# Normalised convolutions, per-image token attention and a routed expert output

A Trainium2 kernel in raw Bass, and a series of changes to it. Each change is traced through the code, then its result is given.

The kernel runs three phases, `prepare`, `attend` and `finish`, over 16 images of 32 channels, with the order between engines written by hand as semaphore counts. `prepare` takes four images per group in five steps: the tensor engine convolves and correlates the new group while it turns keys and computes queries for the previous one, the scalar engine empties PSUM, the vector engine does normalisation and additions, and GpSimd forms and stores residuals. `attend` keeps three slots of `KS`, `US`, `UH` and `V`, finds score maxima some pairs ahead of the score pass, and sends the maxima back by DMA as an extra row. In both phases a PSUM bank or buffer slot is reused after waits that let its last reader finish first. `finish` turns the stored sums into the routed expert output.

## The inputs

The reference program's inputs, by name, type and shape:

~~~text
x: float32 [16, 32, 56, 56]
L0_conv_w2: float32 [32, 32, 1, 3]
L0_conv_p6w: float32 [1, 32, 7, 1]
L0_conv_w7: float32 [32, 1, 1, 5]
L0_conv_w8: float32 [32, 1, 5, 5]
L0_conv_p9w: float32 [1, 1, 7, 32]
L1_attn_Wq: float32 [32, 32]
L1_attn_bq: float32 [32]
L1_attn_Wk: float32 [32, 32]
L1_attn_bk: float32 [32]
L1_attn_Wv: float32 [32, 32]
L1_attn_bv: float32 [32]
L1_ffn_router_w: float32 [32, 8]
L1_ffn_router_b: float32 [8]
L1_ffn_expert_w: float32 [8, 32, 32]
L1_ffn_expert_b: float32 [8, 32]
~~~

## The kernel

This version passes the check below. Parts that the changes do not touch are left out, as marked.

~~~python
import math
from contextlib import ExitStack
from typing import NamedTuple
import numpy as np
import concourse.bass as bass
from concourse import mybir
F32 = mybir.dt.float32
F16 = mybir.dt.float16
ALU = mybir.AluOpType
ACT = mybir.ActivationFunctionType
AX = mybir.AxisListType
N, C, H, W = 16, 32, 56, 56
P = 128
G = P // C
NG = N // G
T = H * W
TILE = 448
NT = T // TILE
TR = TILE // W
NC = -(-T // P)
LAST = T - (NC - 1) * P
NP = NC // 2
JC = NP + 1
TQ = JC * P
E = 8
GN_EPS, LN_EPS = 1e-5, 1e-5
XW, XTOP, XLEFT = W + 6, 4, 6
XLEN = (H + 2 * XTOP) * XW + 12
XS_LEN = XLEN - 2 * (G - 1)
YW, YTOP, YLEFT = W + 4, 3, 2
YLEN = (H + 2 * YTOP) * YW + 8
YS_LEN = (H + YTOP) * YW + 4
GR = 2 * XW
ORDER_0, ORDER = 15, 51
ORDER_F = 29
# ... lines 36 to 66 left out
def build_program(nc, x, wts, out):
    def scratch(name, shape, dt):
        return nc.dram_tensor(name, shape, dt, kind="Internal").ap()
# ... lines 70 to 83 left out
WZ = E * C + E
FI_LOADS = 3 + 6 * G
def finish_tensors(nc, ctx):
    def sb(name, shape, dt=F32):
        return ctx.enter_context(nc.sbuf_tensor("fi_" + name, shape, dt))
    def sem(name):
        return ctx.enter_context(nc.semaphore("fi_" + name))
# ... lines 91 to 94 left out
def prepare(nc, x, wts, scr):
    with ExitStack() as ctx:
        def sb(name, shape, dt=F32):
            return ctx.enter_context(nc.sbuf_tensor("sb_" + name, shape, dt))
        def ps(name, shape, dt=F32):
            return ctx.enter_context(nc.psum_tensor(name, shape, dt))
        def sem(name):
            return ctx.enter_context(nc.semaphore(name))
# ... lines 103 to 122 left out
        TT = sb("TT", [P, 2, 4 * G, P])
        stacks = sb("stacks", [P, G * XS_LEN])
        XS = stacks[:].rearrange("p (n l) -> p n l", n=G)
        stacks2 = sb("stacks2", [P, G * YS_LEN])
        T2S = stacks2[:].rearrange("p (n l) -> p n l", n=G)
        XI = T2[:, 0:T]
        YS_CUT = 23 * YW
        TM = stacks2[:, YS_CUT:YS_CUT + 2 * NC * C].rearrange("p (n k c) -> p n k c", n=2, k=NC)
# ... lines 131 to 135 left out
        TK, XH = sb("TK", [P, 2, NC, C]), sb("XH", [P, 2 * JC * C])
# ... lines 137 to 139 left out
        XH_LEN = 2 * JC * C
# ... lines 141 to 169 left out
        def image(name, r):
            return scr[name][bass.ds(r, 1)].rearrange("a p f -> (a p) f")
        NW = 14
        KSETS, QSETS, QTILE = 2, 4, TQ // 4
        TSETS = G * NT + NT
        HALVES = (range(0, 3), range(3, NT))
        XS_CUT = 32 * XW
        STRIPS = 16 * G * G
        HG = G // 2
        STRIP_ORDER = [p for k in range(G) for j in range(HG) for p in ((j, (HG + j + k) % G), (HG + j, (j + k) % G))]
        def steps(step):
            for g in range(NG + 1):
                step(g, g < NG, g >= 1, g + 1 < NG)
        def turned_set(n, h, k):
            return G * len(HALVES[0]) * h + n * len(HALVES[h]) + k - HALVES[h][0]
        def xrows(ap, row, col, rows=TR):
            a = row * XW + col
            return ap[..., a:a + rows * XW].rearrange("p (r w) -> p r w", w=XW)[:, :, 0:W]
# ... lines 188 to 191 left out
        def _(sp):
            def load(g):
                sp.dma_start(XI, x_g[bass.ds(g, 1)].rearrange("a p t -> (a p) t")).then_inc(x_in, 16)
# ... lines 195 to 219 left out
            def store_keys(m, n, z):
                r = m * G + n
                sp.wait_ge(ks_ready, (r + 1) * KSETS)
                sp.dma_start(image("ks", r), z.KS).then_inc(ks_out, 16)
            def store_queries(m, n, z):
                r = m * G + n
                sp.wait_ge(u_ready, (r + 1) * QSETS)
                sp.dma_start(image("us", r), z.US).then_inc(us_out, 16)
            def store_stacks(m, n, z):
                store_keys(m, n, z)
# ... lines 230 to 268 left out
        def _(pe):
            def conv3(g, i):
                if i in (0, 3):
                    pe.wait_ge(xs_in[i // 3], (g + 1) * STRIPS)
                if i >= 2:
                    pe.wait_ge(t2_ready, g * NT + i - 1)
                for j in range(2):
                    for n in range(G):
                        last = nc.tensor.matmul(psA[C * n:C * n + C, i % 2, 0:TILE], lhs2[:, j, :],
                                                xrows(XS[:, n], XTOP + TR * i, XLEFT - 1 + j),
                                                start=(j == 0), stop=(j == 1))
                last.then_inc(conv3_full, 1)
            def turn_stack(g, n, h):
                for k in HALVES[h]:
                    u = turned_set(n, h, k)
                    if u >= 2:
                        pe.wait_ge(t_free, g * TSETS + u - 1)
                    for q in range(G):
                        a = (XTOP + 2 * (G * k + q)) * XW
                        last = nc.tensor.transpose(psT[0:GR, u % 2, q * P:(q + 1) * P], XS[:, n, a:a + GR], ident[:])
                    last.then_inc(t_full, 1)
            def correlate(g, n, h):
                place = (h * G + n) % 2
                pe.wait_ge(t_free, g * TSETS + turned_set(n, h, HALVES[h][-1]) + 1)
                for i in range(G * len(HALVES[h])):
                    q = i % G
                    last = nc.tensor.matmul(psG[C * q:C * q + C, n * P:(n + 1) * P], TT[0:GR, place, i, 0:C],
                                            TT[0:GR, place, i, :], start=(h == 0 and n == 0 and i < G),
                                            stop=(h == 1 and n == G - 1 and i >= G * (len(HALVES[h]) - 1)))
                    if i == G * len(HALVES[h]) - 1:
                        last.then_inc(gram_done, 1)
            def conv5(g, i, taps=range(7), beside=()):
                if i >= 2 and taps[0] == 0:
                    pe.wait_ge(x1_ready, g * NT + i - 1)
                for j in taps:
                    if j == 5 and i in (0, 2):
                        pe.wait_ge(t2s_in[i // 2], (g + 1) * STRIPS)
                    for n in range(G):
                        o = psA[C * n:C * n + C, (NT + i) % 2, 0:TILE]
                        if j < 5:
                            w, v = lhs8[:, j, :], xrows(XS[:, n], TR * i + 2 * j, 2)
                        else:
                            w, v = lhs10[:, j - 5, n, :], yrows(T2S[:, n], TR * i + YTOP * (6 - j), YLEFT)
                        last = nc.tensor.matmul(o, w, v, start=(j == 0), stop=(j == 6))
                    if j == 6:
                        last.then_inc(conv5_full, 1)
                    if j - taps[0] < len(beside):
                        part, *args = beside[j - taps[0]]
                        part(*args)
            def mix(g):
                for i in range(2):
                    pe.wait_ge(gram_out, g * 2 + i + 1)
                    nc.tensor.matmul(psT[:, i], adder[:], (gsb, gT)[i][:], start=True, stop=True).then_inc(gram_sum, 1)
            def turn_output(g):
                pe.wait_ge(x1_ready, g * NT + NT)
                for k in range(NT):
                    u = G * NT + k
                    pe.wait_ge(t_free, g * TSETS + u - 1)
                    for q in range(min(G, NC - G * k)):
                        a = (G * k + q) * P
                        last = nc.tensor.transpose(psT[:, u % 2, q * P:(q + 1) * P], X1[:, a:a + P], ident[:])
                    last.then_inc(t_full, 1)
            def turn_keys(m, n, s, z):
                r = m * G + n
                if s == 0:
                    pe.wait_ge(y16_ready, r + 1)
                    if r >= 1:
                        pe.wait_ge(u_ready, r * QSETS)
                o = psQ[:, s % 3].bitcast(F16)
                for q in range(min(8, JC - 8 * s)):
# ... lines 339 to 341 left out
            def queries(m, n, i, z):
# ... lines 343 to 345 left out
                elif i == 3:
                    pe.wait_ge(u_ready, r * QSETS + 1)
                o, k = psQ[:, (KSETS + i) % 3, 0:QTILE], z.KS[:, i * QTILE:(i + 1) * QTILE]
                nc.tensor.matmul(o, mhi[:], k, start=True, stop=False)
                nc.tensor.matmul(o, mlo[:], k, start=False, stop=True).then_inc(q_full, 1)
            def step(g, new, old, more):
                m = g - 1
                def keys_of(n):
                    return [(turn_keys, m, n, s, first[n]) for s in range(KSETS)] if old else []
                def queries_of(n):
                    return [(queries, m, n, i, first[n]) for i in range(QSETS)] if old else []
                def run(parts):
                    for part, *args in parts:
                        part(*args)
# ... lines 360 to 364 left out
                            queries(m, n, i, own[n])
                    return
                for i in range(3):
                    conv3(g, i)
                turn_stack(g, 0, 0)
                turn_stack(g, 1, 0)
                correlate(g, 0, 0)
                turn_stack(g, 2, 0)
                correlate(g, 1, 0)
                turn_stack(g, 3, 0)
                correlate(g, 2, 0)
                run(keys_of(0))
                correlate(g, 3, 0)
                for i in range(3, NT):
                    conv3(g, i)
                    run(queries_of(0)[i - 3:i - 2])
                turn_stack(g, 0, 1)
                turn_stack(g, 1, 1)
                correlate(g, 0, 1)
                turn_stack(g, 2, 1)
                correlate(g, 1, 1)
                run(keys_of(1))
                turn_stack(g, 3, 1)
                correlate(g, 2, 1)
                run(queries_of(1)[0:2])
                correlate(g, 3, 1)
                run(queries_of(1)[2:4])
                pe.wait_ge(t2_ready, g * NT + NT)
                conv5(g, 0, range(0, 2))
                mix(g)
                conv5(g, 0, range(2, 5))
                conv5(g, 1, range(0, 5))
                pe.wait_ge(lhs10_ready, g + 1)
                for i in range(2):
                    conv5(g, i, range(5, 7))
                between = {2: keys_of(2), 3: queries_of(2)}
                for i in range(2, NT - 1):
                    conv5(g, i, beside=between.get(i, ()))
                conv5(g, NT - 1, range(0, 4))
                conv5(g, NT - 1, range(4, 7), keys_of(3))
                run(queries_of(3))
                turn_output(g)
            pe.wait_ge(w_dve, 1)
            nc.tensor.matmul(psG[:, 0:P], wqkT4[:, 0], wqkT4[:, 1], start=True, stop=True).then_inc(w_pe, 1)
            pe.wait_ge(w_dve, 2)
            steps(step)
        @block.scalar
        def _(act):
            def to_t2(g, i):
                act.wait_ge(conv3_full, g * NT + i + 1)
                nc.scalar.activation(yrows(T2[:], YTOP + TR * i, YLEFT),
                                     psA[:, i % 2, 0:TILE].rearrange("p (r w) -> p r w", w=W),
                                     ACT.Copy).then_inc(t2_ready, 1)
            def turned(g, n, h, part=slice(None)):
                place = (h * G + n) % 2
                if h * G + n >= 2:
                    act.wait_ge(gram_done, g * 2 * G + h * G + n - 1)
                for k in HALVES[h][part]:
                    u = turned_set(n, h, k)
                    a = G * (k - HALVES[h][0])
                    act.wait_ge(t_full, g * TSETS + u + 1)
                    nc.scalar.activation(TT[0:GR, place, a:a + G, :], psT[0:GR, u % 2].rearrange("p (q s) -> p q s", q=G),
                                         ACT.Copy).then_inc(t_free, 1)
            def squares(m, n, z):
                if n >= 1 and z is first[n]:
                    act.wait_ge(ks_out, m * G * 16 + n * 16)
                act.wait_ge(tm_cen, m * G + n + 1)
                nc.scalar.activation(z.SQ, z.XH, ACT.Square).then_inc(tm_sq, 1)
            def deviations(m, n):
                act.wait_ge(tm_var, m * G + n + 1)
                nc.scalar.activation(lrs[:], lvar[:], ACT.Sqrt).then_inc(tm_std, 1)
            def high_parts(m, n, z):
                r = m * G + n
                if r >= 1:
                    act.wait_ge(k_full, r * KSETS)
                act.wait_ge(xh_ready, r + 1)
                nc.scalar.activation(z.Y[:, :, :, 0, :], z.XR, ACT.Copy).then_inc(y_high, 1)
            def keys(m, n, z):
                for s in range(KSETS):
                    a = 8 * s * P
                    w = min(8 * P, TQ - a)
                    act.wait_ge(k_full, (m * G + n) * KSETS + s + 1)
                    nc.scalar.activation(z.KS[:, a:a + w], psQ[:, s % 3].bitcast(F16)[:, 0:w], ACT.Copy).then_inc(ks_ready, 1)
            def query_high(m, n, tiles, z):
                if n >= 1 and z is first[n]:
                    act.wait_ge(us_out, m * G * 16 + n * 16)
                for i in tiles:
                    act.wait_ge(q_full, (m * G + n) * QSETS + i + 1)
                    nc.scalar.activation(z.US[:, i * QTILE:(i + 1) * QTILE], psQ[:, (KSETS + i) % 3, 0:QTILE],
                                         ACT.Copy).then_inc(u_hi, 1)
            def step(g, new, old, more):
# ... lines 456 to 475 left out
                if old:
                    squares(m, 0, first[0])
                turned(g, 0, 0)
                if old:
                    deviations(m, 0)
                turned(g, 1, 0)
                if old:
                    high_parts(m, 0, first[0])
                turned(g, 2, 0)
                turned(g, 3, 0)
                if old:
                    keys(m, 0, first[0])
                for i in range(3, NT):
                    to_t2(g, i)
                    if old:
                        query_high(m, 0, (i - 3,), first[0])
                turned(g, 0, 1, slice(0, 2))
                if old:
                    squares(m, 1, first[1])
                turned(g, 0, 1, slice(2, None))
                turned(g, 1, 1, slice(0, 2))
                if old:
                    deviations(m, 1)
                turned(g, 1, 1, slice(2, None))
                if old:
                    high_parts(m, 1, first[1])
                turned(g, 2, 1)
                if old:
                    keys(m, 1, first[1])
                turned(g, 3, 1)
                if old:
                    query_high(m, 1, range(QSETS), first[1])
                    squares(m, 2, first[2])
                    deviations(m, 2)
                    high_parts(m, 2, first[2])
                    keys(m, 2, first[2])
                    query_high(m, 2, range(QSETS), first[2])
                if more:
                    act.wait_ge(stat_var, g + 2)
                    nc.scalar.activation(rs[:], var[:], ACT.Sqrt).then_inc(stat_std, 1)
                if old:
                    squares(m, 3, first[3])
                    deviations(m, 3)
                    high_parts(m, 3, first[3])
                    keys(m, 3, first[3])
                    query_high(m, 3, range(QSETS), first[3])
                    act.wait_ge(res_out, m * G * 16 + G * 16)
                act.wait_ge(conv5_full, g * NT + NT)
                for k in range(NT):
                    u = G * NT + k
                    q = min(G, NC - G * k)
                    act.wait_ge(t_full, g * TSETS + u + 1)
                    v = psT[:, u % 2, 0:q * P].rearrange("p (q n c) -> p n q c", n=G, c=C)
# ... lines 529 to 536 left out
        @block.gpsimd
        def _(pool):
            def store_tokens(m, n, z, more):
                r = m * G + n
                pool.wait_ge(res_ready, r + 1)
                pool.dma_start(image("res", r), z.TK.rearrange("p k c -> p (k c)")).then_inc(res_out, 16)
                pool.wait_ge(val_ready, r + 1)
                pool.dma_start(image("val", r), z.XH.rearrange("p k c -> p (k c)")).then_inc(val_out, 16)
                if n < 2 and more:
                    if n == 0:
                        pool.wait_ge(tok_out, m * 16 + 16)
                    pool.wait_ge(res_out, m * G * 16 + (n + 1) * 16)
                    pool.dma_start(TK[:, n].rearrange("p k c -> p (k c)"), image("tokens", r + 2)).then_inc(tk_in, 16)
            def step(g, new, old, more):
                if old:
                    for n in range(G):
                        pool.wait_ge(xh_ready, (g - 1) * G + n + 1)
                        z = first[n] if new else own[n]
                        nc.gpsimd.tensor_tensor(z.TK, z.TK, z.XH, ALU.add).then_inc(res_ready, 1)
                        store_tokens(g - 1, n, z, new)
            steps(step)
        @block.vector
        def _(dve):
# ... lines 560 to 565 left out
            def settled():
                dve.wait_ge(order, base[0] + done[0])
# ... lines 568 to 606 left out
            def statistics(g):
                dve.wait_ge(x_in, g * 16 + 16)
                for i in range(NT):
                    last = nc.vector.bn_stats(stats[:, i, :], XI[:, i * TILE:(i + 1) * TILE])
                link(last)
                nc.vector.memset(tmp1[:], 0.0)
                link(nc.vector.bn_aggr(mv[:], stats[:].rearrange("p a b -> p (a b)")))
                nc.vector.tensor_scalar(var[:], mv[:, 1:2], GN_EPS, None, ALU.add).then_inc(stat_var, 1)
            def normalise(g):
                dve.wait_ge(stat_std, g + 1)
                link(nc.vector.reciprocal(rs[:], rs[:]))
                newton_rsqrt(link, nc.vector, rs[:], var[:], tmp1[:])
                nc.vector.tensor_scalar(xrows(Xp[:], XTOP, XLEFT, H), xi3, mv[:, 0:1], rs[:],
                                        ALU.subtract, ALU.mult).then_inc(xp_ready, 1)
# ... lines 621 to 624 left out
            def per_token(a):
                return a[:].unsqueeze(2).broadcast_to([P, NC, C])
            def centre(m, n, z):
                if n < 2 or z is not first[n]:
                    dve.wait_ge(t_free, m * TSETS + TSETS)
                else:
                    dve.wait_ge(tk_in, m * 2 * 16 + (n - 1) * 16)
                link(nc.vector.tensor_reduce(lsum[:], z.TK, AX.X, ALU.add))
                link(nc.vector.tensor_scalar(lsum[:], lsum[:], 1.0 / C, None, ALU.mult))
                if n >= 1 and z is first[n]:
                    dve.wait_ge(val_out, m * G * 16 + n * 16)
                nc.vector.tensor_tensor(z.XH, z.TK, per_token(lsum), ALU.subtract).then_inc(tm_cen, 1)
            def scale(m, n, z):
                r = m * G + n
                dve.wait_ge(tm_sq, r + 1)
                link(nc.vector.tensor_reduce(lvar[:], z.SQ, AX.X, ALU.add))
                nc.vector.tensor_scalar(lvar[:], lvar[:], 1.0 / C, LN_EPS, ALU.mult, ALU.add).then_inc(tm_var, 1)
                dve.wait_ge(tm_std, r + 1)
                link(nc.vector.reciprocal(lrs[:], lrs[:]))
                newton_rsqrt(link, nc.vector, lrs[:], lvar[:], ltmp[:])
                nc.vector.tensor_tensor(z.XH, z.XH, per_token(lrs), ALU.mult).then_inc(xh_ready, 1)
            def low_parts(m, n, z):
                r = m * G + n
                dve.wait_ge(xh_ready, r + 1)
                dve.wait_ge(y_high, r + 1)
                link(nc.vector.tensor_tensor(z.Y[:, :, :, 1, :], z.XR, z.Y[:, :, :, 0, :], ALU.subtract))
                nc.vector.memset(z.Y16.rearrange("p (a c) -> p a c", c=C)[:, :, 0:1], 1.0).then_inc(y16_ready, 1)
                dve.wait_ge(res_ready, r + 1)
                nc.vector.memset(z.XH[:, :, 0:1], 1.0).then_inc(val_ready, 1)
            def query_low(m, n, z, tiles=range(QSETS)):
                for i in tiles:
                    dve.wait_ge(u_hi, (m * G + n) * QSETS + i + 1)
                    v = z.US[P // 2:P, i * QTILE:(i + 1) * QTILE]
                    nc.vector.tensor_tensor(v, psQ[P // 2:P, (KSETS + i) % 3, 0:QTILE], v, ALU.subtract).then_inc(u_ready, 1)
            def taps_row(rows):
                dve.wait_ge(x1_ready, added[0])
                for i in rows:
                    last = nc.vector.scalar_tensor_tensor(out=x3, in0=yrows(T2[:], YTOP, i, H), scalar=w7e[:, i:i + 1],
                                                          in1=x3, op0=ALU.mult, op1=ALU.add)
                    if i < 4:
                        link(last)
                    else:
                        last.then_inc(taps_done, 1)
            def mixing(g):
                dve.wait_ge(gram_done, g * 2 * G + 2 * G)
                nc.vector.tensor_copy(gsb[:], psG[:]).then_inc(gram_out, 1)
                dve.wait_ge(gram_out, g * 2 + 1)
                nc.vector.transpose(gT[:], gsb[:]).then_inc(gram_out, 1)
            def new_weights(g):
                dve.wait_ge(gram_sum, g * 2 + 2)
                for s in range(G):
                    for i, t in ((0, s), (1, G - 1 - s)):
                        if i == 0 or s < G - 1:
                            v = psT[C * s:C * s + C, 1 - i].rearrange("p (n s c) -> p s n c", n=G, s=G)[:, t]
                            last = nc.vector.tensor_tensor(lhs10[C * s:C * s + C, i], v, p69[C * s:C * s + C, i].unsqueeze(
                                1).broadcast_to([C, G, C]), ALU.mult)
                last.then_inc(lhs10_ready, 1)
            def step(g, new, old, more):
# ... lines 683 to 685 left out
                done[0] = 0
                def add(tiles):
                    for i in tiles:
                        dve.wait_ge(conv5_full, g * NT + i + 1)
                        v = X1[:, i * TILE:(i + 1) * TILE]
                        nc.vector.tensor_tensor(v, psA[:, (NT + i) % 2, 0:TILE], v, ALU.add).then_inc(x1_ready, 1)
                        added[0] += 1
                if old and not new:
# ... lines 694 to 703 left out
                if new:
# ... lines 705 to 707 left out
                    nc.vector.scalar_tensor_tensor(out=x3, in0=xrows(Xp[:], 0, 10, H), scalar=w8e[:, 0:1], in1=xi3,
                                                   op0=ALU.mult, op1=ALU.add).then_inc(xi_used, 1)
                    dve.wait_ge(xi_used, g + 1)
                    inside, end = YTOP * YW + YLEFT, (YTOP + H - 1) * YW + YLEFT + W
# ... lines 712 to 726 left out
                else:
                    taps5((1, 2, 3, 4))
                dve.wait_ge(t2_ready, g * NT + NT)
                taps_row((0,))
                if old:
                    scale(m, 1, z)
                    taps_row((1,))
                    low_parts(m, 1, z)
                    taps_row((2,))
                mixing(g)
                if old:
                    query_low(m, 1, z)
                    z = first[2]
                    centre(m, 2, z)
                new_weights(g)
                if old:
                    scale(m, 2, z)
                else:
                    taps_row((1, 2))
                add((0,))
                if old:
                    low_parts(m, 2, z)
                add((1,))
                taps_row((3, 4))
                dve.wait_ge(taps_done, g + 1)
                add((2,))
                if old:
                    query_low(m, 2, z)
                add((3,))
                if more:
                    statistics(g + 1)
                if old:
                    z = first[3]
                    centre(m, 3, z)
                if more:
                    normalise(g + 1)
                add((4,))
                if old:
                    scale(m, 3, z)
                add((5,))
                if old:
                    low_parts(m, 3, z)
                add((6,))
                if old:
                    query_low(m, 3, z)
                if old:
                    dve.wait_ge(val_out, m * G * 16 + G * 16)
                if more:
                    assert done[0] == (ORDER if old else ORDER_0), done[0]
            statistics(0)
            normalise(0)
            base[0] = done[0]
            FIRST = done[0] + ORDER_0
            steps(step)
def attend(nc, wts, scr, fin):
    with ExitStack() as ctx:
        def sb(name, shape, dt=F32):
            return ctx.enter_context(nc.sbuf_tensor("at_" + name, shape, dt))
        def ps(name, shape, dt=F32):
            return ctx.enter_context(nc.psum_tensor("at_" + name, shape, dt))
        def sem(name):
            return ctx.enter_context(nc.semaphore("at_" + name))
        B = 3
        HALF = P // 2
        NF = NC - 1
        TF = NF * P
        QUADS = NF // G
        STEPS = NT * QUADS
        PARTS = 4
        PC = 2 * TILE // P
        PSTEPS = 2 * QUADS
        SLOTS = 2 * STEPS + PARTS
        UNITS = NF * NT + PARTS
        XPAIRS = UNITS // 2
        LEAD = 32
        LAG = 2
        DELAY = 2
        PRS = 8
        LOADS = 25
        ROWS = 2 * PARTS + 2
        KS, US, UH = sb("KS", [P, B, T], F16), sb("US", [P, B, T], F16), sb("UH", [P, B, T], F16)
        V = sb("V", [P, B, NC + 1, C])
        O = sb("O", [P, B, T])
        PR = sb("PR", [P, PRS, 2, TILE])
        PL = sb("PL", [P, PARTS, TILE])
        XM = sb("XM", [P, NT, NF])
        XE = sb("XE", [P, PARTS])
        negm = sb("negm", [P, PARTS, PC])
# ... lines 815 to 826 left out
        LC = NF - (PARTS - 1) * PC
        def chunks_of(p):
            return PC if p < PARTS - 1 else LC + 1
# ... lines 830 to 833 left out
        def last_pair(p):
            return ((p + 1) * PC * NT - 1) // 2 if p < PARTS - 1 else XPAIRS - 1
        def place(m, i):
            return (m * (UNITS + PARTS) + 2 * i + sum(last_pair(p) + DELAY < i for p in range(PARTS - 1))
                    - (m >= 1 and i < DELAY))
# ... lines 839 to 842 left out
        def ends_at(m, i):
            return [(m, p) for p in range(PARTS) if last_pair(p) == i]
# ... lines 845 to 851 left out
        def turned_parts(m, p):
            return m * (PARTS + 1) + (p + 1 if p < PARTS - 1 else PARTS + 1)
# ... lines 854 to 857 left out
        def first_pairs():
            return [divmod(g, XPAIRS) for g in range(LEAD)]
        def slot(n, s, j):
            return n * SLOTS + 2 * s + s // PSTEPS + j + (s % PSTEPS > 0 or j == 1)
        def half_slot(n, p):
            return n * SLOTS + p * (2 * PSTEPS + 1) + 1
        def half_tiles(bank):
            return 2 * bank, min(2 * bank + 1, NT - 1)
        def rows_in(n, p):
            return 16 * (n * ROWS + (2 * (p + 1) if p < PARTS - 1 else ROWS))
        @block.sync
        def _(sp):
            def load(n):
                b = n % B
                val = scr["val"][n]
                ks, us = scr["ks"][n], scr["us"][n]
                parts = []
                for r, (a, z) in enumerate(((0, TQ), (TQ, T))):
                    k = ks[HALF * r:HALF * r + HALF, 0:z - a]
                    hi, lo = (us[HALF * h + C * r:HALF * h + C * r + C, 0:z - a] for h in range(2))
                    parts += [(KS[0:HALF, b, a:z], k), (KS[HALF:P, b, a:z], k)]
                    for t, at, u in ((US, 0, hi), (US, HALF, lo), (UH, HALF, hi)):
                        parts.append((t[at:at + C, b, a:z], u))
                        for x, y in ((1, C // 2), (C // 2, C)):
                            parts.append((t[at + C + x:at + C + y, b, a:z], u[x:y]))
                for dst, src in (*parts,
                                 (V[:, b, 0:NF].rearrange("p k c -> p (k c)"), val[:, 0:NF * C]),
                                 (V[0:HALF, b, NF], val[0:HALF, NF * C:NC * C]),
                                 (V[HALF:P, b, NC], val[0:HALF, NF * C:NC * C])):
                    sp.dma_start(dst, src).then_inc(k_in[b], 16)
            def max_rows(n, p):
                sp.wait_ge(mrow_ready, n * PARTS + p + 1)
                at = (n * PARTS + p) % 2
                for h in range(2):
# ... lines 892 to 896 left out
                    else:
                        a = PC * P * p
                        sp.dma_start(row[:, a:TF].rearrange("a (k c) -> a k c", k=LC),
                                     mrow[1:LC + 1, at, h]).then_inc(m_in, 16)
                        sp.dma_start(row[:, TF:T], mrow[0:1, at, h, 0:HALF]).then_inc(m_in, 16)
            def store(n):
                sp.wait_ge(o_ready, n * NT + NT)
                sp.dma_start(scr["sums"][n], O[:, n % B]).then_inc(o_out[n % B], 16)
            def finish_weights():
                sp.wait_ge(fin.w_zero, 1)
                sp.dma_start(fin.ident[:], wts["ident"]).then_inc(fin.w_in, 16)
                sp.dma_start(fin.ident16[:], wts["ident16"]).then_inc(fin.w_in, 16)
                sp.dma_start(fin.rev[:], wts["rev"]).then_inc(fin.w_in, 16)
                for dst, dst0, w, b, n in ((fin.wv, fin.wv0, "Wv", "bv", C), (fin.wz, fin.wz0, "wz", "bz", WZ)):
                    for s in range(G):
                        sp.dma_start(dst[C * s + 1:C * s + C, 0:n], wts[w][1:C, :]).then_inc(fin.w_in, 16)
                        sp.dma_start(dst[C * s:C * s + 1, 0:n], wts[b]).then_inc(fin.w_in, 16)
                        sp.dma_start(dst0[C * s + 1:C * s + C, 0:n], wts[w][0:1, :].broadcast_to([C - 1, n])).then_inc(
                            fin.w_in, 16)
# ... lines 916 to 920 left out
            sp.dma_start(ident[:], scr["ident"]).then_inc(c_in, 16)
            sp.wait_ge(zeroed, 1)
            for n in range(B):
                load(n)
# ... lines 925 to 939 left out
        def _(pe):
# ... lines 941 to 953 left out
                    pe.wait_ge(p_ready, at - 1)
                for k in range(2):
                    last = nc.tensor.matmul(psS[:, at % 2, k, 0:TILE], KS[:, b, (2 * c + k) * P:(2 * c + k + 1) * P],
                                            US[:, b, t * TILE:(t + 1) * TILE], start=True, stop=True)
                last.then_inc(s_full, 1)
            def maxima(m, i):
                b, at = m % B, place(m, i)
                if i == 0:
                    pe.wait_ge(k_in[b], 16 * LOADS * (m // B + 1))
                    if m == 0:
                        pe.wait_ge(zeroed, 3)
                    else:
                        pe.wait_ge(row_zeroed, 2 * m if m < B else B - 1 + m)
                if at + 1 >= 3:
                    pe.wait_ge(x_done, at - 1)
                for j in range(2):
                    c, t = unit(2 * i + j)
                    u = (US, UH)[j][HALF * j:HALF * j + HALF, b]
                    k = KS[HALF * j:HALF * j + HALF, b]
                    o = psX[:, (at + j) % 3, 0:TILE]
                    if c == NF:
                        for h, kt in enumerate(half_tiles(t)):
                            last = nc.tensor.matmul(o[HALF * h:HALF * h + HALF], u[:, TF:T], k[:, kt * TILE:(kt + 1) * TILE],
                                                    start=True, stop=True)
                    else:
                        last = nc.tensor.matmul(o, u[:, c * P:(c + 1) * P], k[:, t * TILE:(t + 1) * TILE],
                                                start=True, stop=True)
                    last.then_inc(x_full, 1)
                for part in turns_at(m, i):
                    turn_max(*part)
# ... lines 984 to 1057 left out
        def _(pool):
            def finish_weights_zero():
                for t in (fin.wv, fin.wv0, fin.wz, fin.wz0):
                    nc.gpsimd.memset(t[:], 0.0)
                nc.gpsimd.memset(fin.SUMS[:, :, T:NC * P], 1.0).then_inc(fin.w_zero, 1)
            def finish_weights():
                pool.wait_ge(fin.w_zero, 1)
                pool.wait_ge(fin.w_in, 16 * FI_LOADS)
                nc.gpsimd.tensor_tensor(fin.wv[:], fin.wv[:], fin.wv0[:], ALU.subtract).then_inc(fin.w_step, 1)
                nc.gpsimd.tensor_tensor(fin.wz[:], fin.wz[:], fin.wz0[:], ALU.subtract).then_inc(fin.w_step, 1)
                pool.wait_ge(fin.w_step, 2)
                for s in range(G):
                    nc.gpsimd.memset(fin.wv[C * s:C * s + 1, C:C + 1], 1.0).then_inc(fin.w_step, 1)
                pool.wait_ge(fin.w_step, 2 + G)
                nc.gpsimd.tensor_copy(fin.wz16[:], fin.wz[:]).then_inc(fin.w_step, 1)
                pool.wait_ge(fin.w_step, 3 + G)
                nc.gpsimd.tensor_tensor(fin.wz16[P // 2:P], fin.wz[P // 2:P], fin.wz16[P // 2:P],
                                        ALU.subtract).then_inc(fin.w_ready, 1)
            def rows(m, p):
                k = m * PARTS + p
                h, a = chunks_of(p), k % 2
                pool.wait_ge(x_done, turn_place(m, p) + 1)
                if p == PARTS - 1:
                    pool.wait_ge(halves_done, m + 1)
                if k >= 2:
                    pool.wait_ge(m_in, rows_in(*divmod(k - 2, PARTS)))
                nc.gpsimd.tensor_copy(mrow[0:h, a, 0], mt[0:h, a]).then_inc(order, 1)
                pool.wait_ge(order, k + 1)
                nc.gpsimd.tensor_tensor(mrow[0:h, a, 1], mt[0:h, a], mrow[0:h, a, 0], ALU.subtract).then_inc(mrow_ready, 1)
            def zero_row(n):
                nc.gpsimd.memset(US[C:C + 1, n % B], 0.0).then_inc(row_zeroed, 1)
            for b in range(1, B):
                zero_row(b)
                nc.gpsimd.memset(UH[HALF + C:HALF + C + 1, b], 0.0).then_inc(row_zeroed, 1)
                pool.wait_ge(row_zeroed, 2 * b)
            finish_weights_zero()
            for m in range(N):
                for p in range(PARTS):
                    rows(m, p)
                    if p == 1 and m >= 1 and m - 1 + B < N:
                        pool.wait_ge(v_full, m * NT)
                        zero_row(m - 1 + B)
                        pool.wait_ge(row_zeroed, 2 * (B - 1) + m)
                if m == B + 1:
                    finish_weights()
        @block.vector
        def _(dve):
            def maxima(m, i):
                at = place(m, i)
                for p in range(PARTS):
                    if m >= 1 and i == p * PC * NT // 2:
                        dve.wait_ge(negm_ready, turned_parts(m - 1, p))
                for j in range(2):
                    c, t = unit(2 * i + j)
                    dve.wait_ge(x_full, at + j + 1)
                    o = XE[:, t:t + 1] if c == NF else XM[:, t, c:c + 1]
                    nc.vector.tensor_reduce(o, psX[:, (at + j) % 3, 0:TILE], AX.X, ALU.max).then_inc(x_done, 1)
                for part in ends_at(m, i):
                    max_parts(*part)
                for part in turns_at(m, i):
                    max_turned(*part)
            def max_parts(m, p):
                dve.wait_ge(x_done, place(m, last_pair(p)) + 2)
                h = p == PARTS - 1
                if h:
                    nc.vector.tensor_reduce(negm[:, p, 0:1], XE[:], AX.X, ALU.max, negate=True).then_inc(negm_ready, 1)
                nc.vector.tensor_reduce(negm[:, p, h:chunks_of(p)], XM[:, :, PC * p:PC * p + chunks_of(p) - h].rearrange(
                    "p t c -> p c t"), AX.X, ALU.max, negate=True).then_inc(negm_ready, 1)
            def max_turned(m, p):
                k, at, h = m * PARTS + p, turn_place(m, p), chunks_of(p)
                dve.wait_ge(x_full, at + 1)
                if k >= 2:
                    dve.wait_ge(mrow_ready, k - 1)
                nc.vector.tensor_copy(mt[0:h, k % 2], psX[0:h, at % 3, 0:P]).then_inc(x_done, 1)
                if p == PARTS - 1:
                    dve.wait_ge(x_done, at + 1)
                    nc.vector.tensor_tensor(mt[0:1, k % 2, 0:HALF], mt[0:1, k % 2, 0:HALF], mt[0:1, k % 2, HALF:P],
                                            ALU.min).then_inc(halves_done, 1)
            nc.vector.memset(V[HALF:P, :, NF], 0.0)
            nc.vector.memset(V[0:HALF, :, NC], 0.0).then_inc(zeroed, 1)
            nc.vector.memset(US[C:C + 1, 0], 0.0).then_inc(zeroed, 1)
            nc.vector.memset(UH[HALF + C:HALF + C + 1, 0], 0.0).then_inc(zeroed, 1)
            for m, i in first_pairs():
                maxima(m, i)
            for n in range(N):
                for s in range(STEPS):
                    for m, i in pairs_of(n, s):
                        maxima(m, i)
def finish(nc, scr, out, fin):
    with ExitStack() as ctx:
        def sb(name, shape, dt=F32):
            return ctx.enter_context(nc.sbuf_tensor("fi_" + name, shape, dt))
        def ps(name, shape, dt=F32):
            return ctx.enter_context(nc.psum_tensor("fi_" + name, shape, dt))
        def sem(name):
            return ctx.enter_context(nc.semaphore("fi_" + name))
        TP = NC * P
        NU = NP + 1
        KSETS = 4
        QSETS = -(-NC // G)
        EC = E * C
        ident, ident16, rev, wv, wz16, SUMS, RES = fin.ident, fin.ident16, fin.rev, fin.wv, fin.wz16, fin.SUMS, fin.RES
        sums_in, res_in = fin.sums_in, fin.res_in
        ZS = sb("ZS", [P, 2, TP], F16)
        WT = sb("WT", [P, 2, NC, E])
        OUT = sb("OUT", [P, 2, QSETS * P])
        T1 = sb("T1", [P, 4, NC, C])
        rl = sb("rl", [P, 2, NP + 1])
        XH, SQ = sb("XH", [P, NC, C]), sb("SQ", [P, NC, C])
# ... lines 1167 to 1170 left out
        WE = sb("WE", [P, QSETS, E, G, C])
# ... lines 1172 to 1183 left out
        STORES = 16 * (G + 1)
        FREE_OUT = 16
        FIRST, TURN = 3, 4
# ... lines 1187 to 1195 left out
        def beyond(n, k):
            return not isinstance(n, int) or n > k
# ... lines 1198 to 1228 left out
        def _(pe):
# ... lines 1230 to 1264 left out
            def sums(n, c):
                for s in range(QSETS):
                    pe.wait_ge(folded, n * QSETS + s + 1)
                    if s == 0 and beyond(n, 0):
                        pe.wait_ge(out_ready, n)
# ... lines 1270 to 1311 left out
        def _(act):
            def to_image(n, b, r):
                act.wait_ge(set_done, n * QSETS + QSETS)
                if beyond(n, 1):
                    act.wait_ge(out_done[b], r * STORES + FREE_OUT)
# ... lines 1317 to 1347 left out
        @block.gpsimd
        def _(pool):
            def fold(s, h):
                w = min(G, NC - G * s)
# ... lines 1352 to 1378 left out
            def settled():
                dve.wait_ge(order, base[0] + done[0])
# ... lines 1381 to 1383 left out
            def per_token(a, n=C):
                return a.unsqueeze(2).broadcast_to([P, a.shape[1], n])
# ... lines 1386 to 1484 left out
def layouts(i):
# ... lines 1486 to 1488 left out
    return {
        "ident": np.eye(P, dtype=np.float32),
        "ident16": np.eye(P, dtype=np.float16),
        "eye4": np.tile(np.eye(C, dtype=np.float32), (G, 1)),
        "rev": np.tile(np.arange(E, 0, -1, dtype=np.float32), (P, 1)),
        "w8s": w8[:, :, 0:G].transpose(2, 0, 1).reshape(P, 5),
        "w8e": np.tile(w8[:, :, G], (G, 1)),
        "w7e": np.tile(w7, (G, 1)),
# ... lines 1497 to 1506 left out
def kernel(**inputs):
# ... lines 1508 to 1513 left out
    aps = {n: nc.dram_tensor(n, a.shape, mybir.dt.from_np(a.dtype), kind="ExternalInput").ap()
           for n, a in arrays.items()}
    out = nc.dram_tensor("out", (N, C, H, W), F32, kind="ExternalOutput").ap()
# ... lines 1517 to 1520 left out
~~~

## The check

Each version is built for the chip and then run in the instruction-level simulator with its race detector on. The run must end, and the outputs must be finite and agree with the reference within bounds. A version can fail by a data race (a PSUM bank conflict among them), a semaphore race, a deadlock, NaN or inf, wrong values, a read of memory that it has not written, or a refusal by the build. The simulator fills memory that was never written with NaN and refuses most reads of bytes that still belong to an earlier tile.

## Change 1, to the kernel above

~~~diff
--- before.py
+++ after.py
@@ -298,7 +298,7 @@
                     if i == G * len(HALVES[h]) - 1:
                         last.then_inc(gram_done, 1)
             def conv5(g, i, taps=range(7), beside=()):
-                if i >= 2 and taps[0] == 0:
+                if i >= 2:
                     pe.wait_ge(x1_ready, g * NT + i - 1)
                 for j in taps:
                     if j == 5 and i in (0, 2):
@@ -371,9 +371,9 @@
                 correlate(g, 0, 0)
                 turn_stack(g, 2, 0)
                 correlate(g, 1, 0)
+                run(keys_of(0))
                 turn_stack(g, 3, 0)
                 correlate(g, 2, 0)
-                run(keys_of(0))
                 correlate(g, 3, 0)
                 for i in range(3, NT):
                     conv3(g, i)
@@ -381,14 +381,14 @@
                 turn_stack(g, 0, 1)
                 turn_stack(g, 1, 1)
                 correlate(g, 0, 1)
+                run(keys_of(1))
                 turn_stack(g, 2, 1)
                 correlate(g, 1, 1)
-                run(keys_of(1))
+                run(queries_of(1)[0:2])
                 turn_stack(g, 3, 1)
                 correlate(g, 2, 1)
-                run(queries_of(1)[0:2])
+                run(queries_of(1)[2:4])
                 correlate(g, 3, 1)
-                run(queries_of(1)[2:4])
                 pe.wait_ge(t2_ready, g * NT + NT)
                 conv5(g, 0, range(0, 2))
                 mix(g)
@@ -397,12 +397,9 @@
                 pe.wait_ge(lhs10_ready, g + 1)
                 for i in range(2):
                     conv5(g, i, range(5, 7))
-                between = {2: keys_of(2), 3: queries_of(2)}
-                for i in range(2, NT - 1):
+                between = {2: keys_of(2), 3: queries_of(2), 4: keys_of(3), 5: queries_of(3)}
+                for i in range(2, NT):
                     conv5(g, i, beside=between.get(i, ()))
-                conv5(g, NT - 1, range(0, 4))
-                conv5(g, NT - 1, range(4, 7), keys_of(3))
-                run(queries_of(3))
                 turn_output(g)
             pe.wait_ge(w_dve, 1)
             nc.tensor.matmul(psG[:, 0:P], wqkT4[:, 0], wqkT4[:, 1], start=True, stop=True).then_inc(w_pe, 1)
@@ -482,9 +479,9 @@
                 if old:
                     high_parts(m, 0, first[0])
                 turned(g, 2, 0)
+                if old:
+                    keys(m, 0, first[0])
                 turned(g, 3, 0)
-                if old:
-                    keys(m, 0, first[0])
                 for i in range(3, NT):
                     to_t2(g, i)
                     if old:
@@ -499,24 +496,24 @@
                 turned(g, 1, 1, slice(2, None))
                 if old:
                     high_parts(m, 1, first[1])
+                    keys(m, 1, first[1])
                 turned(g, 2, 1)
                 if old:
-                    keys(m, 1, first[1])
+                    query_high(m, 1, (0, 1), first[1])
                 turned(g, 3, 1)
                 if old:
-                    query_high(m, 1, range(QSETS), first[1])
-                    squares(m, 2, first[2])
-                    deviations(m, 2)
-                    high_parts(m, 2, first[2])
-                    keys(m, 2, first[2])
-                    query_high(m, 2, range(QSETS), first[2])
+                    query_high(m, 1, (2, 3), first[1])
+                    for n in (2, 3):
+                        squares(m, n, first[n])
+                        deviations(m, n)
+                        high_parts(m, n, first[n])
+                        if n == 2:
+                            keys(m, n, first[n])
+                            query_high(m, n, range(QSETS), first[n])
                 if more:
                     act.wait_ge(stat_var, g + 2)
                     nc.scalar.activation(rs[:], var[:], ACT.Sqrt).then_inc(stat_std, 1)
                 if old:
-                    squares(m, 3, first[3])
-                    deviations(m, 3)
-                    high_parts(m, 3, first[3])
                     keys(m, 3, first[3])
                     query_high(m, 3, range(QSETS), first[3])
                     act.wait_ge(res_out, m * G * 16 + G * 16)
@@ -733,9 +730,9 @@
                     taps_row((1,))
                     low_parts(m, 1, z)
                     taps_row((2,))
+                    query_low(m, 1, z)
                 mixing(g)
                 if old:
-                    query_low(m, 1, z)
                     z = first[2]
                     centre(m, 2, z)
                 new_weights(g)
@@ -752,23 +749,21 @@
                 add((2,))
                 if old:
                     query_low(m, 2, z)
+                    z = first[3]
+                    centre(m, 3, z)
                 add((3,))
+                if old:
+                    scale(m, 3, z)
+                if old:
+                    low_parts(m, 3, z)
                 if more:
                     statistics(g + 1)
-                if old:
-                    z = first[3]
-                    centre(m, 3, z)
+                add((4,))
                 if more:
                     normalise(g + 1)
-                add((4,))
-                if old:
-                    scale(m, 3, z)
-                add((5,))
-                if old:
-                    low_parts(m, 3, z)
-                add((6,))
                 if old:
                     query_low(m, 3, z)
+                add((5, 6))
                 if old:
                     dve.wait_ge(val_out, m * G * 16 + G * 16)
                 if more:
~~~

The change moves the `turn_keys` and `queries` parts earlier in the tensor engine's step, lets `conv5` wait on `x1_ready` for any tap range, and reorders the scalar and vector steps. Two things are to be checked: whether `query_low(m, 1, z)` can complete before `correlate(g, 3, 1)` is issued, and whether the `x1_ready` and `u_ready` waits in tiles 4 to 6 of `conv5` can all be met.

Tile 3 of `queries` uses `psQ` bank (2 + 3) % 3 = 2, the bank of tile 0, and waits for `u_ready` at `r * QSETS + 1`; for image 1 it stands before `correlate(g, 3, 1)`. The vector step runs `query_low(m, 1, z)` before `mixing(g)`, where `gram_done` must reach all eight. The tensor engine issues `keys_of(1)`, `turn_stack(g, 2, 1)`, `queries_of(1)[0:2]`, `turn_stack(g, 3, 1)`, and the scalar step drains them in that order. `turned(g, 3, 1)` needs `gram_done` at g * 8 + 6, which `correlate(g, 1, 1)` gives. All four query tiles drain without the last correlation.

`conv5` tiles 4, 5 and 6 wait for `x1_ready` at g * 7 + 3, 4 and 5, the adds of tiles 2, 3 and 4. `add((3,))` needs no tile past 3; `low_parts(m, 3, z)` follows it and releases `keys_of(3)` inside tile 4. `add((4,))` needs tile 4. Then `query_low(m, 3, z)` releases query 3 inside tile 5. `add((5, 6))` comes later, and tile 6 needs none of it.

Verdict: it passes the check.

Result: the version passed the check.

## Change 2, on top of change 1

~~~diff
--- before.py
+++ after.py
@@ -797,7 +797,7 @@
         LAG = 2
         DELAY = 2
         PRS = 8
-        LOADS = 25
+        LOADS = 19
         ROWS = 2 * PARTS + 2
         KS, US, UH = sb("KS", [P, B, T], F16), sb("US", [P, B, T], F16), sb("UH", [P, B, T], F16)
         V = sb("V", [P, B, NC + 1, C])
@@ -870,11 +870,10 @@
                 for r, (a, z) in enumerate(((0, TQ), (TQ, T))):
                     k = ks[HALF * r:HALF * r + HALF, 0:z - a]
                     hi, lo = (us[HALF * h + C * r:HALF * h + C * r + C, 0:z - a] for h in range(2))
-                    parts += [(KS[0:HALF, b, a:z], k), (KS[HALF:P, b, a:z], k)]
-                    for t, at, u in ((US, 0, hi), (US, HALF, lo), (UH, HALF, hi)):
-                        parts.append((t[at:at + C, b, a:z], u))
-                        for x, y in ((1, C // 2), (C // 2, C)):
-                            parts.append((t[at + C + x:at + C + y, b, a:z], u[x:y]))
+                    parts += [(KS[0:HALF, b, a:z], k), (KS[HALF:P, b, a:z], k), (US[0:C, b, a:z], hi),
+                              (US[C + 1:HALF, b, a:z], hi[1:C]), (US[HALF:HALF + C, b, a:z], lo),
+                              (US[HALF + C + 1:P, b, a:z], lo[1:C]), (UH[HALF:HALF + C, b, a:z], hi),
+                              (UH[HALF + C + 1:P, b, a:z], hi[1:C])]
                 for dst, src in (*parts,
                                  (V[:, b, 0:NF].rearrange("p k c -> p (k c)"), val[:, 0:NF * C]),
                                  (V[0:HALF, b, NF], val[0:HALF, NF * C:NC * C]),
@@ -955,10 +954,7 @@
                 b, at = m % B, place(m, i)
                 if i == 0:
                     pe.wait_ge(k_in[b], 16 * LOADS * (m // B + 1))
-                    if m == 0:
-                        pe.wait_ge(zeroed, 3)
-                    else:
-                        pe.wait_ge(row_zeroed, 2 * m if m < B else B - 1 + m)
+                    pe.wait_ge(row_zeroed, max(m, B - 1) + 2)
                 if at + 1 >= 3:
                     pe.wait_ge(x_done, at - 1)
                 for j in range(2):
@@ -1081,10 +1077,11 @@
                 nc.gpsimd.tensor_tensor(mrow[0:h, a, 1], mt[0:h, a], mrow[0:h, a, 0], ALU.subtract).then_inc(mrow_ready, 1)
             def zero_row(n):
                 nc.gpsimd.memset(US[C:C + 1, n % B], 0.0).then_inc(row_zeroed, 1)
-            for b in range(1, B):
+            for b in range(B):
                 zero_row(b)
-                nc.gpsimd.memset(UH[HALF + C:HALF + C + 1, b], 0.0).then_inc(row_zeroed, 1)
-                pool.wait_ge(row_zeroed, 2 * b)
+            pool.wait_ge(row_zeroed, B)
+            nc.gpsimd.memset(UH[HALF + C:HALF + C + 1, :, :], 0.0).then_inc(row_zeroed, 1)
+            pool.wait_ge(row_zeroed, B + 1)
             finish_weights_zero()
             for m in range(N):
                 for p in range(PARTS):
@@ -1092,7 +1089,6 @@
                     if p == 1 and m >= 1 and m - 1 + B < N:
                         pool.wait_ge(v_full, m * NT)
                         zero_row(m - 1 + B)
-                        pool.wait_ge(row_zeroed, 2 * (B - 1) + m)
                 if m == B + 1:
                     finish_weights()
         @block.vector
@@ -1130,8 +1126,6 @@
                                             ALU.min).then_inc(halves_done, 1)
             nc.vector.memset(V[HALF:P, :, NF], 0.0)
             nc.vector.memset(V[0:HALF, :, NC], 0.0).then_inc(zeroed, 1)
-            nc.vector.memset(US[C:C + 1, 0], 0.0).then_inc(zeroed, 1)
-            nc.vector.memset(UH[HALF + C:HALF + C + 1, 0], 0.0).then_inc(zeroed, 1)
             for m, i in first_pairs():
                 maxima(m, i)
             for n in range(N):
~~~

The change merges split loads of `US` and `UH`, sets `LOADS` to 19, and moves all row zeroing for these buffers to GpSimd, counted by `row_zeroed`. Two things are to be checked: whether `max(m, B - 1) + 2` covers every memset whose row `maxima` reads for image `m`, and whether `load` issues exactly `LOADS` transfers that together write every row except those zeroed or filled elsewhere.

GpSimd issues `zero_row` for three slots, then one memset of `UH[HALF + C:HALF + C + 1, :, :]`, so `row_zeroed` reaches 3 and then 4. Images 0 to 2 wait for max(m, 2) + 2 = 4. For k of 3 and up, `zero_row(k)` is issued on trip m = k - 2 as increment k + 2, and image k waits for k + 2. The Trainium skill's page "TensorE: Matmul & The Clock Gate" gives GpSimd a strict FIFO per core, so that count covers every earlier memset too. The trip needs `rows` of image k - 2 and an unchanged `v_full` count, so image k does not wait on itself.

`parts` holds 8 entries for each of two column ranges, and three `V` entries follow: 16 + 3 = 19. `US` receives rows 0–31, 33–63, 64–95 and 97–127, `UH` rows 64–95 and 97–127, exactly what the split slices covered. GpSimd zeroes row 32 of `US` and row 96 of `UH`. `sp.wait_ge(zeroed, 1)` is met by the `V` memset.

Verdict: it passes the check.

Result: the version passed the check.

## Change 3, on top of change 2

~~~diff
--- before.py
+++ after.py
@@ -397,9 +397,12 @@
                 pe.wait_ge(lhs10_ready, g + 1)
                 for i in range(2):
                     conv5(g, i, range(5, 7))
-                between = {2: keys_of(2), 3: queries_of(2), 4: keys_of(3), 5: queries_of(3)}
-                for i in range(2, NT):
+                between = {2: keys_of(2), 3: queries_of(2)}
+                for i in range(2, NT - 1):
                     conv5(g, i, beside=between.get(i, ()))
+                conv5(g, NT - 1, range(0, 4))
+                conv5(g, NT - 1, range(4, 7), keys_of(3))
+                run(queries_of(3))
                 turn_output(g)
             pe.wait_ge(w_dve, 1)
             nc.tensor.matmul(psG[:, 0:P], wqkT4[:, 0], wqkT4[:, 1], start=True, stop=True).then_inc(w_pe, 1)
@@ -479,9 +482,9 @@
                 if old:
                     high_parts(m, 0, first[0])
                 turned(g, 2, 0)
+                turned(g, 3, 0)
                 if old:
                     keys(m, 0, first[0])
-                turned(g, 3, 0)
                 for i in range(3, NT):
                     to_t2(g, i)
                     if old:
@@ -1089,6 +1092,7 @@
                     if p == 1 and m >= 1 and m - 1 + B < N:
                         pool.wait_ge(v_full, m * NT)
                         zero_row(m - 1 + B)
+                        pool.wait_ge(row_zeroed, m + B + 1)
                 if m == B + 1:
                     finish_weights()
         @block.vector
~~~

The change issues `keys_of(3)` and `queries_of(3)` in and after the last `conv5` tile, moves `keys(m, 0, first[0])` after `turned(g, 3, 0)`, and adds a `row_zeroed` wait after the later `zero_row` calls. Two things are to be checked: whether `query_low(m, 3, z)` ahead of `add((5, 6))` leaves no circular wait with `conv5`, and whether `turn_stack(g, 3, 0)` can proceed before `keys` drains `psQ`.

After `add((4,))` the vector step runs `normalise(g + 1)`, `query_low(m, 3, z)` and only then `add((5, 6))`. `query_low` waits for `u_hi`, hence for `queries_of(3)`, which follows both calls of `conv5(g, NT - 1, ...)`. In both, tile 6 waits for `x1_ready` at g * 7 + 5, which `add((4,))` supplies; tile 5 waits for g * 7 + 4. `keys_of(3)`, beside taps 4 and 5, needs `low_parts(m, 3, z)` and `query_low(m, 2, z)`, both ahead of `add((4,))`. Query 3 waits for tile 0 of `query_low` alone. The tensor engine reaches `queries_of(3)` without adds 5 and 6.

`turn_stack(g, 3, 0)` handles sets 9, 10 and 11 and waits for `t_free` at g * 35 + 8, 9 and 10. Eight and nine come from `turned(g, 2, 0)`, ten from `turned(g, 3, 0)`, which stands ahead of `keys`. `keys_of(0)` has filled `psQ` banks 0 and 1, which stay full until `keys` copies them. The new GpSimd wait asks for m + 4, and 4 + m increments are already issued.

Verdict: it passes the check.

Result: the version passed the check.

## Change 4, on top of change 2

~~~diff
--- before.py
+++ after.py
@@ -954,7 +954,7 @@
                 b, at = m % B, place(m, i)
                 if i == 0:
                     pe.wait_ge(k_in[b], 16 * LOADS * (m // B + 1))
-                    pe.wait_ge(row_zeroed, max(m, B - 1) + 2)
+                    pe.wait_ge(row_zeroed, m + 1)
                 if at + 1 >= 3:
                     pe.wait_ge(x_done, at - 1)
                 for j in range(2):
~~~

The change replaces the `row_zeroed` threshold that `maxima` awaits before an image's first matmuls, from `max(m, B - 1) + 2` to `m + 1`. Two things are to be checked: whether the new count, for images below `B`, implies that the memset of the `UH` row has finished, and whether for later images it implies that `zero_row(m)` has finished on the reused `US` slot.

`zero_row` raises `row_zeroed` to 1, 2 and 3 for the three `US` slots; `pool.wait_ge(row_zeroed, B)` holds the `UH` memset back until 3, and that memset makes 4. Image 0 now waits for 1, images 1 and 2 for 2 and 3, and each count is reached before the `UH` memset starts. `k_in[b]` counts loads, which write `UH` rows 64–95 and 97–127, never row 96. For m = 0, i = 0 `place` gives 0, so no `x_done` wait applies. The j = 1 matmul reads `UH[64:128, 0]`, row 96 included. Nothing orders it behind the memset, which comes after 3 × 3,136 elements of `zero_row` and covers 9,408 more. The matmul is let through to a row that `attend` has not written.

For later images `zero_row(m)` is increment m + 2. Image 3 waits for 4, which the start-up memsets alone supply, so this wait no longer covers the memset of row 32 in its reused `US` slot. Image 3 comes three images after image 0 has read `UH`.

Verdict: it reads memory that it has not written, or goes out of bounds.

Result: the version read memory that it had not written, or went out of bounds.

~~~text
RuntimeError: Attempt to read data for sbuf tensor at_UH (id: 60) accessed memory that's potentially conflicting with
  - sb_stacks (line 98, 
~~~

## Change 5, on top of change 2

~~~diff
--- before.py
+++ after.py
@@ -298,7 +298,7 @@
                     if i == G * len(HALVES[h]) - 1:
                         last.then_inc(gram_done, 1)
             def conv5(g, i, taps=range(7), beside=()):
-                if i >= 2:
+                if i >= 2 and taps[0] == 0:
                     pe.wait_ge(x1_ready, g * NT + i - 1)
                 for j in taps:
                     if j == 5 and i in (0, 2):
@@ -1089,6 +1089,7 @@
                     if p == 1 and m >= 1 and m - 1 + B < N:
                         pool.wait_ge(v_full, m * NT)
                         zero_row(m - 1 + B)
+                        pool.wait_ge(row_zeroed, m + B + 1)
                 if m == B + 1:
                     finish_weights()
         @block.vector
~~~

The change limits the `x1_ready` wait in `conv5` to calls whose taps start at 0, and makes GpSimd wait on `row_zeroed` after each later `zero_row`. Two things are to be checked: whether every tile with `i >= 2` still waits before its first write to a reused `psA` bank, and whether `row_zeroed` reaches `m + B + 1` from increments already issued at that point.

Only tiles 0 and 1 go through `conv5` in split calls, with `range(0, 2)`, `range(2, 5)`, `range(0, 5)` and `range(5, 7)`. Their `psA` banks, (7 + i) % 2, were last filled by `conv3`, and `pe.wait_ge(t2_ready, g * NT + NT)` stands ahead of them. `for i in range(2, NT)` calls `conv5` with the default `taps=range(7)`, so `taps[0] == 0` is true for tiles 2 to 6. Each waits before tap 0 for `x1_ready` at g * 7 + i - 1, which includes the add of tile i - 2, the last user of its bank.

The start-up memsets add 3 + 1 = 4 to `row_zeroed`. `zero_row(m - 1 + B)` runs once on each trip from m = 1 to m = 13, so after the call on trip m there are 4 + m increments issued. The wait asks for m + B + 1 = m + 4: 5 on trip 1, 17 on trip 13. All of them come from GpSimd instructions ahead of the wait in its own program, so it holds GpSimd only until its own memset completes.

Verdict: it passes the check.

Result: the version passed the check.
